# A change to a kernel

A Trainium2 kernel in raw Bass. Each change is traced through the code before it is run; then its result is given, and at the end why.

## The inputs

From the reference program:

~~~python
kernel_name = 'mk_cond_resid_d2_seqx_r8_4d8286'
_drawn_inputs = setup_inputs
def setup_inputs(seed: int=0):
    np.random.seed(seed)
    _w = jnp.asarray
    def _rec_inputs():
        import jax
        import jax.numpy as jnp
        _rk = jax.random.key(seed)
        x = -0.000125 + 0.9999 * jax.random.normal(jax.random.fold_in(_rk, 1), (64, 32, 512), jnp.float32)
        _lenS = 32 - jax.random.randint(jax.random.fold_in(_rk, 7), (64,), 0, max(1, 32 // 4) + 1, jnp.int32)
        _lenS2 = 32 - jax.random.randint(jax.random.fold_in(_rk, 8), (64,), 0, max(1, 32 // 4) + 1, jnp.int32)
        itok_B_3_7 = jax.random.randint(jax.random.fold_in(_rk, 11), (64,), 3, 8, jnp.int32)
        itok_B_0_15 = jax.random.randint(jax.random.fold_in(_rk, 12), (64,), 0, 16, jnp.int32)
        return (x, itok_B_3_7, itok_B_0_15)
    x, itok_B_3_7, itok_B_0_15 = _rec_inputs()
    def _L0_cond_setup():
        import jax, jax.numpy as jnp
        import numpy as np
        MAX_LORAS, OUT, IN = (8, 512, 512)
        B, S = (4, 256)
        key = jax.random.key(seed)
        k1, k2, k3 = jax.random.split(key, 3)
        x = jax.random.normal(k1, (B, S, IN), dtype=jnp.float32)
        weight = jax.random.normal(k2, (MAX_LORAS, OUT, IN), dtype=jnp.float32) * 0.02
        adapter_ids = jax.random.randint(k3, (B,), 0, MAX_LORAS, dtype=jnp.int32)
        return {'x': x, 'weight': weight, 'adapter_ids': adapter_ids}
    _L0_cond_all = _L0_cond_setup()
    _L0_cond_in = {k: v for k, v in _L0_cond_all.items() if k in ('weight',)}
    del _L0_cond_all
    def _L1_cond_setup():
        import jax, jax.numpy as jnp
        import numpy as np
        B, C, T = (64, 32, 512)
        S, D = (16, 32)
        key = jax.random.key(seed)
        k1, k2, k3 = jax.random.split(key, 3)
        x = jax.random.normal(k1, (B, C, T), dtype=jnp.float32)
        condition = jax.random.randint(k2, (B,), 0, S, dtype=jnp.int64)
        bound = float(np.sqrt(6.0 / C))
        weights = jax.random.uniform(k3, (S, C, D), dtype=jnp.float32, minval=-bound, maxval=bound)
        return {'x': x, 'condition': condition, 'weights': weights}
    _L1_cond_all = _L1_cond_setup()
    _L1_cond_in = {k: v for k, v in _L1_cond_all.items() if k in ('weights',)}
    del _L1_cond_all
    return {'x': x, 'itok_B_3_7': itok_B_3_7, 'itok_B_0_15': itok_B_0_15, 'L0_cond_weight': _L0_cond_in['weight'], 'L1_cond_weights': _L1_cond_in['weights']}
def setup_inputs(seed=0):
    import zlib
    import numpy as np
    out = dict(_drawn_inputs(seed))
    spreads = {}
    factors = {}
    for name, (base, spread) in spreads.items():
        noise = np.random.default_rng([zlib.crc32(name.encode()), seed]).standard_normal(out[name].shape)
        drawn = base * np.exp(spread * noise) if base else spread * noise
        out[name] = jnp.asarray(drawn.astype(out[name].dtype))
    for name, factor in factors.items():
        out[name] = (out[name] * factor).astype(out[name].dtype)
    return out
~~~

## The kernel

This version passes the check below.

~~~python
from contextlib import ExitStack
import concourse.bass as bass
import numpy as np
from concourse import mybir
F32 = mybir.dt.float32
BF16 = mybir.dt.bfloat16
F32R = mybir.dt.float32r
I32 = mybir.dt.int32
ALU = mybir.AluOpType
AX = mybir.AxisListType
ENG = mybir.EngineType
P = 128
BATCH, CH, STEPS = 64, 32, 512
ADAPTERS, CONDS = 8, 16
ROWS = BATCH * CH
SLOTS = P // CH
CHUNKS = STEPS // P
NAT = BATCH // SLOTS
MIN_TILES = BATCH // SLOTS
MAX_TILES = (BATCH + ADAPTERS * (SLOTS - 1)) // SLOTS
ALL_SLOTS = MAX_TILES * SLOTS
U_COLS = ROWS + (SLOTS - 1) * CH
U_BANKS = 4
W_RING = 4
U_RING = 3
Z_RING = 8
Z_BANKS = 4
WARM_UP = 7
TRIO = (NAT - 3, NAT - 2, NAT - 1)
TO_DVE = (10, 11)
TO_ACT = tuple(n for n in range(TRIO[0]) if n not in TO_DVE)
BY_BOTH = 2
BY_POOL = (0, 1, 2, 4, 6, 8, 9, 10, 12, 15)
BY_DVE = tuple(range(BY_BOTH)) + tuple(n for n in range(NAT) if n not in BY_POOL)
EYE_AFTER, ROWS_AFTER = 3, 6
FIRST_AFTER = 13
HI_AFTER = {9: 2}
LO_BY_POOL, LO_BY_DVE = (0, 2), (1, 3)
H_ALL = 0
H_SLOT = H_ALL + BATCH
H_ADAPTER = H_SLOT + ALL_SLOTS
H_ROW = H_ADAPTER + 1
H_BATCH = H_ROW + 1
H_END = H_BATCH + 1
T_EYE = 0
T_W1 = T_EYE + CH
T_COND = T_W1 + CONDS * CH
T_END = T_COND + BATCH
M_START, M_PLACE, M_NEXT, M_WIDTH = 0, 1, 2, 4
def build(nc, x, head, tab, w0, out):
    with ExitStack() as ctx:
        def sb(name, shape, dt=F32):
            return ctx.enter_context(nc.sbuf_tensor(name, shape, dt))
        def ps(name, shape):
            return ctx.enter_context(nc.psum_tensor(name, shape, F32))
        def sem(name):
            return ctx.enter_context(nc.semaphore(name))
        x_all = sb("x_all", [P, NAT, STEPS])
        blocks = sb("blocks", [P, NAT, P])
        u_raw = sb("u_raw", [P, CHUNKS, U_COLS])
        u_hi = sb("u_hi", [P, U_RING, STEPS], F32R)
        u_lo = sb("u_lo", [P, U_RING, STEPS], F32R)
        w_raw = sb("w_raw", [P, W_RING, CHUNKS * STEPS])
        w_hi = sb("w_hi", [P, W_RING, CHUNKS * STEPS], F32R)
        w_lo = sb("w_lo", [P, W_RING, CHUNKS * STEPS], F32R)
        z_tile = sb("z_tile", [P, Z_RING, STEPS])
        head_sb = sb("head_sb", [BATCH, H_END], I32)
        eye_sb = sb("eye_sb", [P, P])
        tab_sb = sb("tab_sb", [P, T_END])
        act_dummy = sb("act_dummy", [1, 1])
        col_32 = sb("col_32", [BATCH, 1], BF16)
        zero = sb("zero", [1, 1], I32)
        key_own = sb("key_own", [BATCH, 1])
        key_all = sb("key_all", [BATCH, BATCH])
        before = sb("before", [BATCH, BATCH], BF16)
        n_later = sb("n_later", [BATCH, 1])
        pos = sb("pos", [BATCH, 1])
        pos_row = sb("pos_row", [1, BATCH], I32)
        onehot = sb("onehot", [BATCH, ADAPTERS], BF16)
        below = sb("below", [BATCH, ADAPTERS])
        tiles = sb("tiles", [BATCH, ADAPTERS], I32)
        present = sb("present", [BATCH, ADAPTERS])
        pads = sb("pads", [BATCH, ADAPTERS])
        terms = sb("terms", [BATCH, 3, ADAPTERS])
        n_pads = sb("n_pads", [BATCH, 1])
        n_below = sb("n_below", [BATCH, 1])
        place = sb("place", [BATCH, 1])
        id_own = sb("id_own", [BATCH, 1])
        in_slot = sb("in_slot", [BATCH, ALL_SLOTS], BF16)
        at_place = sb("at_place", [BATCH, ADAPTERS], BF16)
        cols = sb("cols", [BATCH, 4], BF16)
        spare = sb("spare", [1, ALL_SLOTS])
        bases = sb("bases", [1, ALL_SLOTS])
        out_row = sb("out_row", [1, ALL_SLOTS], I32)
        meta = sb("meta", [1, MAX_TILES, M_WIDTH], I32)
        risen = sb("risen", [1, MAX_TILES])
        used = sb("used", [1, ADAPTERS], I32)
        totals = sb("totals", [1, 2], I32)
        lowest = sb("lowest", [1, 1], I32)
        u_ps = [ps(f"u_ps{i}", [P, STEPS]) for i in range(U_BANKS)]
        z_ps = [ps(f"z_ps{i}", [P, STEPS]) for i in range(2)]
        rows_ps = ps("rows_ps", [P, STEPS])
        slots_ps = ps("slots_ps", [P, STEPS])
        head_landed = sem("head_landed")
        eye_zeroed = sem("eye_zeroed")
        eye_made = sem("eye_made")
        tab_landed = sem("tab_landed")
        tab_copied = sem("tab_copied")
        x_landed = [sem(f"x_landed{n}") for n in range(TRIO[1])]
        x_half_landed = [[sem(f"x_half_landed{h}_{n}") for n in TRIO[1:]] for h in range(2)]
        chunk_landed = [sem(f"chunk_landed{c}") for c in range(CHUNKS)]
        weight_landed = [sem(f"weight_landed{k}") for k in range(ADAPTERS)]
        blocks_zeroed = sem("blocks_zeroed")
        pool_block = sem("pool_block")
        dve_block = sem("dve_block")
        trio_ready = sem("trio_ready")
        act_half_moved = sem("act_half_moved")
        dve_half_moved = sem("dve_half_moved")
        u_lo_half = sem("u_lo_half")
        u_hi_chunk = sem("u_hi_chunk")
        u_hi_rest = sem("u_hi_rest")
        first_lo = sem("first_lo")
        col_set = sem("col_set")
        zero_set = sem("zero_set")
        table_step = sem("table_step")
        before_ready = sem("before_ready")
        pos_ps_ready = sem("pos_ps_ready")
        pos_ready = sem("pos_ready")
        onehot_ready = sem("onehot_ready")
        counts_ready = sem("counts_ready")
        cols_ready = sem("cols_ready")
        rows_ready = sem("rows_ready")
        lowest_ready = sem("lowest_ready")
        used_ready = sem("used_ready")
        meta_ready = sem("meta_ready")
        u_ready = sem("u_ready")
        act_moved = sem("act_moved")
        dve_moved = sem("dve_moved")
        raw_end_zeroed = sem("raw_end_zeroed")
        eye_added = sem("eye_added")
        w_hi_ready = sem("w_hi_ready")
        w_split = sem("w_split")
        u_hi_ready = sem("u_hi_ready")
        u_split = sem("u_split")
        z_ready = sem("z_ready")
        z_copied = sem("z_copied")
        z_stored = [sem(f"z_stored{i}") for i in range(Z_RING)]
        pool_stored = sem("pool_stored")
        ended = sem("ended")
        def head_f(start, width=1, rows=BATCH):
            return head_sb[0:rows, start:start + width].bitcast(F32)
        def head_i(start, width=1, rows=BATCH):
            return head_sb[0:rows, start:start + width]
        def fours(engine, row, at, largest, count=SLOTS):
            _, values = nc.values_load_multi_w_load_instructions(
                row[0:1, at:at + count], engines=[engine], min_val=0, max_val=largest,
                skip_runtime_bounds_check_because="made on the chip from counts of the 64 batches")
            return values
        def idle_load(eng):
            eng.wait_ge(zero_set, 1)
            eng.value_load(zero[0:1, 0:1], min_val=0, max_val=0)
        def total(eng, at, least, largest):
            return eng.value_load(totals[0:1, at:at + 1], min_val=least, max_val=largest)
        def new_place(eng, t):
            return eng.value_load(meta[0:1, t - 1, M_NEXT:M_NEXT + 1], min_val=0, max_val=ADAPTERS - 1)
        def chunk(c):
            return slice(c * STEPS, (c + 1) * STEPS)
        def chunk_of(parts, k, c):
            return parts[:, k, chunk(c)] if isinstance(k, int) else parts[:, bass.ds(k % W_RING, 1), chunk(c)].squeeze(1)
        def by_chunk(ap):
            return ap.rearrange("p (c m) -> p c m", m=P)
        cond_row = tab_sb[0:1, T_COND:T_END].bitcast(I32)
        def conds(n, which, count=1):
            return fours(which, cond_row, SLOTS * n, CONDS - 1, SLOTS * count)
        def two_conds(n, which, first):
            return fours(which, cond_row, SLOTS * n + first, CONDS - 1, SLOTS // 2)
        def ones(shape, dt=F32):
            return nc.const_aps.tensor(1.0, shape, dt)
        def diagonal_slot(n, engine, j, cond, source):
            rows = slice(j * CH, (j + 1) * CH)
            weights = tab_sb[source, T_W1:T_COND].rearrange("p (s d) -> p s d", d=CH)
            return engine.tensor_tensor(blocks[rows, n, rows], weights[:, bass.ds(cond, 1), :].squeeze(1),
                                        tab_sb[source, T_EYE:T_EYE + CH], ALU.add)
        def halves(h):
            return slice(h * CHUNKS // 2, (h + 1) * CHUNKS // 2)
        def trio_bank(i, h):
            return ((z_ps[1], slots_ps, rows_ps), [u_ps[n % U_BANKS] for n in TRIO])[h][i]
        def places(which, n):
            return fours(which, pos_row, SLOTS * n, ROWS - CH)
        def moved_half(copy, i, h, at):
            for j in range(SLOTS):
                last = copy(u_raw[:, halves(h), bass.ds(at[j], CH)],
                            by_chunk(trio_bank(i, h)[:])[:, halves(h), j * CH:(j + 1) * CH])
            return last
        def z_bank(t):
            return (z_ps[0], z_ps[1], u_ps[0], u_ps[1])[t % Z_BANKS]
        def columns(h):
            return slice(h * STEPS // 2, (h + 1) * STEPS // 2)
        def numbers(which, t, count=1):
            row = fours(which, meta[:].rearrange("o t m -> o (t m)"), M_WIDTH * t, ROWS - CH, M_WIDTH * count)
            return [(row[i], nc.s_assert_within(row[i + M_NEXT], 0, ADAPTERS - 1))
                    for i in range(0, M_WIDTH * count, M_WIDTH)]
        def moved_before(n):
            return (TO_ACT if n in TO_ACT else TO_DVE).index(n) + 1
        prog = ctx.enter_context(nc.Block())
        @prog.sync
        def _(sp):
            sp.dma_start(head_sb[:], head).then_inc(head_landed, 16)
            def load_x(n):
                sp.dma_start(x_all[:, n, :], x[n * P:(n + 1) * P, :]).then_inc(x_landed[n], 16)
            def load_w(k):
                which = sp.value_load(used[0:1, k:k + 1], min_val=0, max_val=ADAPTERS - 1)
                for h in range(2):
                    half = slice(h * CHUNKS // 2 * STEPS, (h + 1) * CHUNKS // 2 * STEPS)
                    sp.dma_start(w_raw[:, k, half],
                                 w0[bass.ds(which, 1), :, half].rearrange("a p n -> p (a n)")
                                 ).then_inc(weight_landed[k], 16)
            for n in range(FIRST_AFTER):
                load_x(n)
            sp.wait_ge(lowest_ready, 1)
            which = sp.value_load(lowest[0:1, 0:1], min_val=0, max_val=ADAPTERS - 1)
            def load_chunk(c):
                sp.dma_start(w_raw[:, 0, chunk(c)],
                             w0[bass.ds(which, 1), :, chunk(c)].rearrange("a p n -> p (a n)")
                             ).then_inc(chunk_landed[c], 16)
            load_chunk(0)
            load_chunk(1)
            for n in range(FIRST_AFTER, TRIO[1]):
                load_x(n)
            load_chunk(2)
            for h in range(2):
                for i, n in enumerate(TRIO[1:]):
                    sp.dma_start(x_all[:, n, columns(h)], x[n * P:(n + 1) * P, columns(h)]
                                 ).then_inc(x_half_landed[h][i], 16)
            load_chunk(3)
            sp.wait_ge(used_ready, 1)
            n_used = total(sp, 1, 1, ADAPTERS)
            def load_from(k):
                with sp.If(n_used > k):
                    load_w(k)
                    if k + 1 < W_RING:
                        load_from(k + 1)
                    sp.sem_inc(ended, 1)
            load_from(1)
            sp.wait_ge(meta_ready, 1)
            n_tiles = total(sp, 0, MIN_TILES, MAX_TILES)
            def store(t):
                to = fours(ENG.SP, out_row, SLOTS * t, (BATCH + ALL_SLOTS - 1) * CH)
                sp.wait_ge(z_copied, t + 1)
                for j in range(SLOTS if t + 1 < MIN_TILES else SLOTS // 2):
                    sp.dma_start(out[bass.ds(to[j], CH), :],
                                 z_tile[j * CH:(j + 1) * CH, t % Z_RING, :]).then_inc(z_stored[t % Z_RING], 16)
            def stored(last):
                for buf in range(Z_RING):
                    held = range(buf, last + 1, Z_RING)
                    by_pool = sum(t + 1 >= MIN_TILES for t in held)
                    sp.wait_ge(z_stored[buf], 16 * (SLOTS * len(held) - by_pool))
                sp.wait_ge(pool_stored, 16 * (last + 2 - MIN_TILES))
            def store_from(t):
                store(t)
                if t + 1 == MAX_TILES:
                    stored(t)
                    return
                with sp.If(n_tiles > t + 1):
                    store_from(t + 1)
                with sp.Else():
                    stored(t)
            for t in range(MIN_TILES - 1):
                store(t)
            store_from(MIN_TILES - 1)
        @prog.gpsimd
        def _(pool):
            nc.gpsimd.memset(zero[:], 0).then_inc(zero_set, 1)
            nc.gpsimd.memset(col_32[:], float(CH)).then_inc(col_set, 1)
            for q in range(4):
                nc.gpsimd.memset(blocks[:, q * NAT // 4:(q + 1) * NAT // 4, :], 0.0).then_inc(blocks_zeroed, 1)
                if q % 2 == 1:
                    idle_load(pool)
            def slot(n, j, cond):
                return diagonal_slot(n, nc.gpsimd, j, cond, slice(j * CH, (j + 1) * CH))
            def block(n):
                cond = conds(n, ENG.Pool)
                for j in range(SLOTS):
                    last = slot(n, j, cond[j])
                last.then_inc(pool_block, 1)
            def diagonal(k, first, last):
                squares = w_raw[:, k % W_RING, :].rearrange("p (m c) -> p m c", c=P)
                return squares[:, first * (CHUNKS + 1):(last - 1) * (CHUNKS + 1) + 1:CHUNKS + 1, :]
            def add_eye(k, first=0, last=CHUNKS):
                ident = eye_sb[:].unsqueeze(1).broadcast_to([P, last - first, P])
                at = diagonal(k, first, last)
                nc.gpsimd.tensor_tensor(at, at, ident, ALU.add).then_inc(eye_added, 1)
            def add_eyes(k):
                for c in range(CHUNKS):
                    add_eye(k, c, c + 1)
            pool.wait_ge(tab_landed, 16)
            cond = two_conds(0, ENG.Pool, 0)
            pool.wait_ge(blocks_zeroed, 4)
            slot(0, 0, cond[0])
            pool.wait_ge(tab_copied, 1)
            slot(0, 1, cond[1]).then_inc(pool_block, 1)
            cond = two_conds(1, ENG.Pool, 0)
            slot(1, 0, cond[0])
            slot(1, 1, cond[1]).then_inc(pool_block, 1)
            pool.wait_ge(tab_copied, SLOTS - 1)
            for n in BY_POOL[BY_BOTH:]:
                block(n)
            def eye_first(c):
                pool.wait_ge(chunk_landed[c], 16)
                add_eye(0, c, c + 1)
            def lo_first(c):
                pool.wait_ge(w_hi_ready, c + 1)
                nc.gpsimd.tensor_tensor(chunk_of(w_lo, 0, c), chunk_of(w_raw, 0, c),
                                        chunk_of(w_hi, 0, c).bitcast(F32), ALU.subtract).then_inc(w_split, 1)
            pool.wait_ge(eye_made, 1)
            pool.wait_ge(pool_block, len(BY_POOL))
            eye_first(0)
            eye_first(1)
            eye_first(2)
            lo_first(0)
            lo_first(2)
            eye_first(3)
            pool.wait_ge(meta_ready, 1)
            n_used = total(pool, 1, 1, ADAPTERS)
            pool.wait_ge(u_split, 1)
            def weights_from(k):
                with pool.If(n_used > k):
                    if k >= W_RING:
                        pool.wait_ge(w_split, CHUNKS * (k - W_RING + 1) - len(LO_BY_DVE))
                        pool.wait_ge(first_lo, len(LO_BY_DVE))
                        which = pool.value_load(used[0:1, k:k + 1], min_val=0, max_val=ADAPTERS - 1)
                        for h in range(2):
                            half = slice(h * CHUNKS // 2 * STEPS, (h + 1) * CHUNKS // 2 * STEPS)
                            pool.dma_start(w_raw[:, k % W_RING, half],
                                           w0[bass.ds(which, 1), :, half].rearrange("a p n -> p (a n)")
                                           ).then_inc(weight_landed[k], 16)
                    pool.wait_ge(weight_landed[k], 32)
                    add_eyes(k)
                    if k + 1 < ADAPTERS:
                        weights_from(k + 1)
                    pool.sem_inc(ended, 1)
            weights_from(1)
            n_tiles = total(pool, 0, MIN_TILES, MAX_TILES)
            def store_fourth_from(t):
                to = pool.value_load(out_row[0:1, SLOTS * t + SLOTS - 1:SLOTS * t + SLOTS], min_val=0,
                                     max_val=(BATCH + ALL_SLOTS - 1) * CH)
                pool.wait_ge(z_copied, t + 1)
                pool.dma_start(out[bass.ds(to, CH), :],
                               z_tile[P - CH:P, t % Z_RING, :]).then_inc(pool_stored, 16)
                if t + 1 == MAX_TILES:
                    return
                with pool.If(n_tiles > t + 1):
                    store_fourth_from(t + 1)
                    pool.sem_inc(ended, 1)
            store_fourth_from(MIN_TILES - 1)
            pool.sem_inc(ended, 1)
        @prog.scalar
        def _(act):
            act.dma_start(tab_sb[0:CH, :], tab).then_inc(tab_landed, 16)
            nc.scalar.copy(act_dummy[:], ones([1, 1]))
            act.wait_ge(tab_landed, 16)
            for j in range(1, SLOTS):
                nc.scalar.copy(tab_sb[j * CH:(j + 1) * CH, 0:T_COND], tab_sb[0:CH, 0:T_COND]
                               ).then_inc(tab_copied, 1)
            def make_eye():
                act.wait_ge(eye_zeroed, 1)
                for j in range(SLOTS):
                    rows = slice(j * CH, (j + 1) * CH)
                    last = nc.scalar.copy(eye_sb[rows, rows], tab_sb[0:CH, T_EYE:T_EYE + CH])
                last.then_inc(eye_made, 1)
            def out_of_psum(n):
                if n == 0:
                    act.wait_ge(pos_ready, 1)
                at = places(ENG.Activation, n)
                act.wait_ge(u_ready, n + 1)
                for j in range(SLOTS):
                    last = nc.scalar.copy(u_raw[:, :, bass.ds(at[j], CH)],
                                          by_chunk(u_ps[n % U_BANKS][:])[:, :, j * CH:(j + 1) * CH])
                last.then_inc(act_moved, 1)
            def hi_first(c):
                act.wait_ge(eye_added, c + 1)
                nc.scalar.copy(chunk_of(w_hi, 0, c), chunk_of(w_raw, 0, c)).then_inc(w_hi_ready, 1)
            def hi_of(t, k):
                with act.If(k > 0):
                    if t >= W_RING:
                        act.wait_ge(z_ready, t - W_RING + 1)
                    for c in range(CHUNKS):
                        act.wait_ge(eye_added, k * CHUNKS + (c + 1))
                        nc.scalar.copy(chunk_of(w_hi, k, c), chunk_of(w_raw, k, c)).then_inc(w_hi_ready, 1)
            def out_rows(t):
                return fours(ENG.Activation, out_row, SLOTS * t, (BATCH + ALL_SLOTS - 1) * CH)
            def z_out(t):
                act.wait_ge(z_ready, t + 1)
                if t >= Z_RING:
                    act.wait_ge(z_stored[t % Z_RING], 16 * SLOTS * (t // Z_RING))
                nc.scalar.copy(z_tile[:, t % Z_RING, :], z_bank(t)[:]).then_inc(z_copied, 1)
            def store_rest(t, to):
                act.wait_ge(z_copied, t + 1)
                for j in range(SLOTS // 2, SLOTS - 1):
                    act.dma_start(out[bass.ds(to[j], CH), :],
                                  z_tile[j * CH:(j + 1) * CH, t % Z_RING, :]).then_inc(z_stored[t % Z_RING], 16)
            def u_high(t, start):
                if t >= U_RING:
                    act.wait_ge(z_ready, t - U_RING + 1)
                nc.scalar.copy(by_chunk(u_hi[:, t % U_RING, :]), u_raw[:, :, bass.ds(start, P)]
                               ).then_inc(u_hi_ready, 1)
            def parts_ahead(t, start, new):
                if t + 2 < MAX_TILES:
                    u_high(t + 2, start)
                if t + 3 < MAX_TILES:
                    hi_of(t + 3, new)
                    return numbers(ENG.Activation, t + 3)[0]
                return None, None
            def step(t, start, new):
                ahead = parts_ahead(t, start, new)
                z_out(t)
                return ahead
            def step_from(t, start, new, to):
                z_out(t)
                ahead = parts_ahead(t, start, new)
                store_rest(t, to)
                if t + 1 == MAX_TILES:
                    return
                to = out_rows(t + 1)
                with act.If(n_tiles > t + 1):
                    step_from(t + 1, *ahead, to)
                    act.sem_inc(ended, 1)
            made = 0
            for n in TO_ACT:
                out_of_psum(n)
                if n == EYE_AFTER:
                    make_eye()
                while made < HI_AFTER.get(n, 0):
                    hi_first(made)
                    made += 1
                if n == TO_ACT[-2]:
                    at = fours(ENG.Activation, pos_row, SLOTS * TRIO[0], ROWS - CH, 3 * SLOTS)
                    hi_first(2)
            for i in range(2):
                act.wait_ge(trio_ready, i + 1)
                moved_half(nc.scalar.copy, i, 0, at[SLOTS * i:SLOTS * (i + 1)]).then_inc(act_half_moved, 1)
            act.wait_ge(raw_end_zeroed, 1)
            act.wait_ge(dve_moved, len(TO_DVE))
            act.wait_ge(act_moved, len(TO_ACT))
            act.wait_ge(act_half_moved, 2)
            act.wait_ge(dve_half_moved, 1)
            for c in range(CHUNKS // 2):
                nc.scalar.copy(u_hi[:, 0, c * P:(c + 1) * P], u_raw[:, c, 0:P]).then_inc(u_hi_chunk, 1)
            for i in (1, 2):
                act.wait_ge(trio_ready, 4 + i)
                moved_half(nc.scalar.copy, i, 1, at[SLOTS * i:SLOTS * (i + 1)]).then_inc(act_half_moved, 1)
            hi_first(CHUNKS - 1)
            act.wait_ge(meta_ready, 1)
            (_, new), (start, following) = numbers(ENG.Activation, 0, 2)
            act.wait_ge(act_half_moved, 4)
            act.wait_ge(dve_half_moved, 2)
            u_high(1, start)
            hi_of(1, new)
            hi_of(2, following)
            n_tiles = total(act, 0, MIN_TILES, MAX_TILES)
            (start, new), = numbers(ENG.Activation, 2)
            for t in range(MIN_TILES - 1):
                start, new = step(t, start, new)
            step_from(MIN_TILES - 1, start, new, out_rows(MIN_TILES - 1))
            act.sem_inc(ended, 1)
        @prog.vector
        def _(dve):
            v = nc.vector
            marked = [0]
            def mark(ins):
                marked[0] += 1
                ins.then_inc(table_step, 1)
                return marked[0]
            def after(step):
                dve.wait_ge(table_step, step)
            v.memset(u_raw[:, :, ROWS:U_COLS], 0.0).then_inc(raw_end_zeroed, 1)
            emptied = mark(v.memset(meta[:], 0))
            v.memset(eye_sb[:], 0.0).then_inc(eye_zeroed, 1)
            idle_load(dve)
            idle_load(dve)
            def slot(n, j, cond):
                return diagonal_slot(n, v, j, cond, slice(0, CH))
            def block(n):
                cond = conds(n, ENG.DVE)
                for j in range(SLOTS):
                    last = slot(n, j, cond[j])
                last.then_inc(dve_block, 1)
            dve.wait_ge(tab_landed, 16)
            cond = two_conds(0, ENG.DVE, 2)
            dve.wait_ge(head_landed, 16)
            mark(v.tensor_scalar(key_own[:], head_i(H_ADAPTER), float(BATCH), head_f(H_ROW), ALU.mult, ALU.add))
            keyed = mark(v.scalar_tensor_tensor(key_all[:], head_i(H_ALL, BATCH), float(BATCH), head_f(H_SLOT, BATCH),
                                                ALU.mult, ALU.add))
            adapter_no = head_f(H_SLOT, ADAPTERS)
            v.tensor_tensor(onehot[:], head_i(H_ADAPTER).broadcast_to([BATCH, ADAPTERS]), adapter_no, ALU.is_equal
                            ).then_inc(onehot_ready, 1)
            after(keyed)
            v.scalar_tensor_tensor(before[:], key_all[:], key_own[:], ones([BATCH, BATCH]), ALU.is_gt, ALU.mult,
                                   accum_out=n_later[:]).then_inc(before_ready, 1)
            dve.wait_ge(blocks_zeroed, 4)
            slot(0, 2, cond[0])
            slot(0, 3, cond[1]).then_inc(dve_block, 1)
            cond = two_conds(1, ENG.DVE, 2)
            dve.wait_ge(pos_ps_ready, 1)
            v.tensor_copy(pos_row[:], z_ps[0][0:1, 0:BATCH]).then_inc(pos_ready, 1)
            slot(1, 2, cond[0])
            slot(1, 3, cond[1]).then_inc(dve_block, 1)
            v.tensor_reduce(lowest[:], head_i(H_ALL, BATCH, 1), AX.X, ALU.min).then_inc(lowest_ready, 1)
            identified = mark(v.tensor_copy(id_own[:], head_i(H_ADAPTER)))
            mark(v.tensor_copy(cols[:, 2:3], head_f(H_BATCH)))
            after(identified)
            mark(v.tensor_scalar(below[:], adapter_no, id_own[:], None, ALU.is_lt))
            dve.wait_ge(before_ready, 1)
            placed = mark(v.tensor_scalar(pos[:], n_later[:], -1.0, float(BATCH - 1), ALU.mult, ALU.add))
            for n in BY_DVE[BY_BOTH:BY_BOTH + 3]:
                block(n)
            dve.wait_ge(counts_ready, 1)
            counts = z_ps[1][0:BATCH, 0:ADAPTERS]
            tiled = mark(v.tensor_scalar(tiles[:], counts, 1.0 / SLOTS, 0.5 - 0.5 / SLOTS, ALU.mult, ALU.add))
            seen = mark(v.tensor_scalar(present[:], counts, 0.0, None, ALU.is_gt))
            after(tiled)
            padded = mark(v.scalar_tensor_tensor(pads[:], tiles[:], float(SLOTS), counts, ALU.mult, ALU.subtract))
            mark(v.scalar_tensor_tensor(terms[:, 0, :], counts, 1.0, below[:], ALU.mult, ALU.mult,
                                        accum_out=n_below[:]))
            after(seen)
            mark(v.scalar_tensor_tensor(terms[:, 1, :], present[:], 1.0, below[:], ALU.mult, ALU.mult,
                                        accum_out=place[:]))
            after(padded)
            summed = mark(v.scalar_tensor_tensor(terms[:, 2, :], pads[:], 1.0, below[:], ALU.mult, ALU.mult,
                                                 accum_out=n_pads[:]))
            after(summed)
            mark(v.tensor_scalar(in_slot[:], head_f(H_SLOT, ALL_SLOTS), pos[:], n_pads[:], ALU.subtract, ALU.is_equal))
            mark(v.tensor_scalar(at_place[:], adapter_no, place[:], None, ALU.is_equal))
            mark(v.tensor_scalar(cols[:, 0:1], pos[:], float(CH), None, ALU.mult))
            mark(v.tensor_copy(cols[:, 1:2], place[:]))
            done = mark(v.tensor_scalar(cols[:, 3:4], pos[:], n_below[:], id_own[:], ALU.is_equal, ALU.mult))
            after(done)
            with nc.allow_low_precision(reason="small whole numbers"):
                v.tensor_reduce(totals[:, 0:1], tiles[0:1, :], AX.X, ALU.add).then_inc(cols_ready, 1)
                mark(v.tensor_reduce(totals[:, 1:2], present[0:1, :], AX.X, ALU.add))
            def out_of_psum(n, at):
                dve.wait_ge(u_ready, n + 1)
                for j in range(SLOTS):
                    last = v.tensor_copy(u_raw[:, :, bass.ds(at[j], CH)],
                                         by_chunk(u_ps[n % U_BANKS][:])[:, :, j * CH:(j + 1) * CH])
                last.then_inc(dve_moved, 1)
            def chunk_lo(k, c):
                v.tensor_tensor(chunk_of(w_lo, k, c), chunk_of(w_raw, k, c),
                                chunk_of(w_hi, k, c).bitcast(F32), ALU.subtract).then_inc(w_split, 1)
            def lo_of(k):
                with dve.If(k > 0):
                    for c in range(CHUNKS):
                        dve.wait_ge(w_hi_ready, k * CHUNKS + (c + 1))
                        chunk_lo(k, c)
            def u_low(t, start):
                dve.wait_ge(u_hi_ready, t)
                if t >= U_RING:
                    dve.wait_ge(z_ready, t - U_RING + 1)
                v.tensor_tensor(by_chunk(u_lo[:, t % U_RING, :]), u_raw[:, :, bass.ds(start, P)],
                                by_chunk(u_hi[:, t % U_RING, :].bitcast(F32)), ALU.subtract).then_inc(u_split, 1)
            def lo_first(c):
                dve.wait_ge(w_hi_ready, c + 1)
                v.tensor_tensor(chunk_of(w_lo, 0, c), chunk_of(w_raw, 0, c),
                                chunk_of(w_hi, 0, c).bitcast(F32), ALU.subtract).then_inc(first_lo, 1)
            block(BY_DVE[BY_BOTH + 3])
            dve.wait_ge(rows_ready, 1)
            v.tensor_copy(used[:], rows_ps[0:1, 64:64 + ADAPTERS]).then_inc(used_ready, 1)
            after(emptied)
            filled = mark(v.tensor_copy(meta[:, :, M_START:M_START + 2].rearrange("o t v -> o v t"),
                                        rows_ps[0:1, 0:2 * MAX_TILES].rearrange("o (v t) -> o v t", v=2)))
            spared = mark(v.scalar_tensor_tensor(spare[:], slots_ps[0:1, 0:ALL_SLOTS], 0.0,
                                                 head_f(H_SLOT, ALL_SLOTS, 1), ALU.is_equal, ALU.mult))
            based = mark(v.tensor_scalar(bases[:], slots_ps[0:1, 0:ALL_SLOTS], float(ROWS), None, ALU.add))
            after(filled)
            rose = mark(v.tensor_tensor(risen[:, 1:], meta[:, 1:, M_PLACE], meta[:, :MAX_TILES - 1, M_PLACE], ALU.is_gt))
            after(based)
            mark(v.scalar_tensor_tensor(out_row[:], spare[:], float(CH), bases[:], ALU.mult, ALU.add))
            after(rose)
            final = mark(v.tensor_tensor(meta[:, :MAX_TILES - 1, M_NEXT], meta[:, 1:, M_PLACE], risen[:, 1:], ALU.mult))
            after(final)
            v.memset(risen[:, 0:1], 0.0).then_inc(meta_ready, 1)
            for n in BY_DVE[BY_BOTH + 4:]:
                block(n)
            for n in TO_DVE:
                out_of_psum(n, places(ENG.DVE, n))
            lo_first(1)
            at_last, at_first = places(ENG.DVE, TRIO[2]), places(ENG.DVE, TRIO[0])
            raw, high = u_raw[:, :, 0:P], by_chunk(u_hi[:, 0, :])
            low = by_chunk(u_lo[:, 0, :])
            def low_half(h):
                return v.tensor_tensor(low[:, halves(h)], raw[:, halves(h)], high[:, halves(h)].bitcast(F32),
                                       ALU.subtract)
            dve.wait_ge(trio_ready, 3)
            moved_half(v.tensor_copy, 2, 0, at_last).then_inc(dve_half_moved, 1)
            dve.wait_ge(trio_ready, 4)
            moved_half(v.tensor_copy, 0, 1, at_first).then_inc(dve_half_moved, 1)
            dve.wait_ge(raw_end_zeroed, 1)
            dve.wait_ge(act_moved, len(TO_ACT))
            dve.wait_ge(dve_moved, len(TO_DVE))
            dve.wait_ge(act_half_moved, 2)
            dve.wait_ge(dve_half_moved, 1)
            dve.wait_ge(u_hi_chunk, CHUNKS // 2)
            low_half(0).then_inc(u_lo_half, 1)
            dve.wait_ge(act_half_moved, 4)
            dve.wait_ge(dve_half_moved, 2)
            v.tensor_copy(high[:, halves(1)], raw[:, halves(1)]).then_inc(u_hi_rest, 1)
            dve.wait_ge(u_hi_rest, 1)
            low_half(1).then_inc(u_split, 1)
            lo_first(3)
            (_, new), (start, following) = numbers(ENG.DVE, 0, 2)
            def step(t, now, new):
                u_low(t, now)
                if t + 1 < MAX_TILES:
                    ahead, = numbers(ENG.DVE, t + 1)
                    lo_of(new)
                    return ahead
            def step_from(t, now, new):
                with dve.If(n_tiles > t):
                    ahead = step(t, now, new)
                    if t + 1 < MAX_TILES:
                        step_from(t + 1, *ahead)
                    dve.sem_inc(ended, 1)
            lo_of(new)
            for t in range(1, MIN_TILES):
                start, following = step(t, start, following)
            n_tiles = total(dve, 0, MIN_TILES, MAX_TILES)
            step_from(MIN_TILES, start, following)
            dve.sem_inc(ended, 1)
        @prog.tensor
        def _(pe):
            def warm(times, columns):
                for _ in range(times):
                    nc.tensor.matmul(u_ps[U_BANKS - 1][:, 0:columns], ones([P, P], BF16), ones([P, columns], BF16))
            warm(WARM_UP, STEPS)
            pe.wait_ge(onehot_ready, 1)
            nc.tensor.matmul(z_ps[1][0:BATCH, 0:ADAPTERS], ones([BATCH, BATCH], BF16), onehot[:]).then_inc(counts_ready, 1)
            pe.wait_ge(col_set, 1)
            pe.wait_ge(before_ready, 1)
            nc.tensor.matmul(z_ps[0][0:1, 0:BATCH], col_32[:], before[:]).then_inc(pos_ps_ready, 1)
            def mix(n):
                pe.wait_ge(x_landed[n], 16)
                if n in BY_DVE:
                    pe.wait_ge(dve_block, BY_DVE.index(n) + 1)
                if n in BY_POOL:
                    pe.wait_ge(pool_block, BY_POOL.index(n) + 1)
                if n >= U_BANKS:
                    pe.wait_ge(act_moved if n - U_BANKS in TO_ACT else dve_moved, moved_before(n - U_BANKS))
                mixed(n, range(CHUNKS), u_ps[n % U_BANKS]).then_inc(u_ready, 1)
            def mixed(n, chunks, result):
                for c in chunks:
                    last = nc.tensor.matmul(result[:, c * P:(c + 1) * P],
                                            x_all[:, n, c * P:(c + 1) * P], blocks[:, n, :])
                return last
            def mix_trio():
                pe.wait_ge(meta_ready, 1)
                for i, n in enumerate(TRIO):
                    if i == 0:
                        pe.wait_ge(x_landed[n], 16)
                    else:
                        pe.wait_ge(x_half_landed[0][i - 1], 16)
                    if n in BY_DVE:
                        pe.wait_ge(dve_block, BY_DVE.index(n) + 1)
                    if n in BY_POOL:
                        pe.wait_ge(pool_block, BY_POOL.index(n) + 1)
                    mixed(n, range(CHUNKS // 2), trio_bank(i, 0)).then_inc(trio_ready, 1)
                for i, n in enumerate(TRIO):
                    held = n - U_BANKS
                    if i > 0:
                        pe.wait_ge(x_half_landed[1][i - 1], 16)
                    pe.wait_ge(act_moved if held in TO_ACT else dve_moved, moved_before(held))
                    mixed(n, range(CHUNKS // 2, CHUNKS), trio_bank(i, 1)).then_inc(trio_ready, 1)
            def rows():
                pe.wait_ge(cols_ready, 1)
                firsts = in_slot[:].rearrange("b (t j) -> b j t", j=SLOTS)[:, 0, :]
                for i in range(2):
                    nc.tensor.matmul(rows_ps[0:1, i * MAX_TILES:(i + 1) * MAX_TILES], cols[:, i:i + 1], firsts)
                nc.tensor.matmul(slots_ps[0:1, 0:ALL_SLOTS], cols[:, 2:3], in_slot[:])
                nc.tensor.matmul(rows_ps[0:1, 64:64 + ADAPTERS], cols[:, 3:4], at_place[:]).then_inc(rows_ready, 1)
            def place_of(t):
                return pe.value_load(meta[0:1, t, M_PLACE:M_PLACE + 1], min_val=0, max_val=ADAPTERS - 1)
            def product(t, k, between=None):
                if t > 0:
                    pe.wait_ge(w_hi_ready, (k + 1) * CHUNKS)
                    pe.wait_ge(u_hi_ready, t)
                if t >= Z_BANKS:
                    pe.wait_ge(z_copied, t - Z_BANKS + 1)
                u = t % U_RING
                def add(u_part, w_part, c, first=False, last=False):
                    return nc.tensor.matmul(z_bank(t)[:], u_part[:, u, c * P:(c + 1) * P], chunk_of(w_part, k, c),
                                            start=first, stop=last)
                if t == 0:
                    def low_made(c):
                        if c in LO_BY_DVE:
                            pe.wait_ge(first_lo, LO_BY_DVE.index(c) + 1)
                        else:
                            pe.wait_ge(w_split, LO_BY_POOL.index(c) + 1)
                    for c in range(2):
                        pe.wait_ge(u_hi_chunk, c + 1)
                        pe.wait_ge(w_hi_ready, c + 1)
                        add(u_hi, w_hi, c, first=(c == 0))
                    for c in range(2):
                        low_made(c)
                        add(u_hi, w_lo, c)
                    pe.wait_ge(u_lo_half, 1)
                    for c in range(2):
                        add(u_lo, w_hi, c)
                    pe.wait_ge(u_hi_rest, 1)
                    pe.wait_ge(w_hi_ready, CHUNKS - 1)
                    add(u_hi, w_hi, 2)
                    low_made(2)
                    add(u_hi, w_lo, 2)
                    pe.wait_ge(u_split, 1)
                    add(u_lo, w_hi, 2)
                    pe.wait_ge(w_hi_ready, CHUNKS)
                    add(u_hi, w_hi, 3)
                    add(u_lo, w_hi, 3)
                    low_made(3)
                    add(u_hi, w_lo, 3, last=True).then_inc(z_ready, 1)
                    return
                for c in range(CHUNKS):
                    add(u_hi, w_hi, c, first=(c == 0))
                pe.wait_ge(w_split, (k + 1) * CHUNKS - len(LO_BY_DVE))
                pe.wait_ge(first_lo, len(LO_BY_DVE))
                for c in range(CHUNKS):
                    add(u_hi, w_lo, c)
                found = between() if between else None
                pe.wait_ge(u_split, t + 1)
                for c in range(CHUNKS):
                    last = add(u_lo, w_hi, c, last=(c == CHUNKS - 1))
                last.then_inc(z_ready, 1)
                return found
            def product_from(t):
                product(t, place_of(t))
                if t + 1 == MAX_TILES:
                    return
                with pe.If(n_tiles > t + 1):
                    product_from(t + 1)
                    pe.sem_inc(ended, 1)
            warm(1, STEPS // 2)
            for n in range(TRIO[0]):
                mix(n)
                if n == ROWS_AFTER:
                    rows()
            mix_trio()
            second = place_of(1)
            product(0, 0)
            product(1, second)
            n_tiles = product(2, place_of(2), lambda: total(pe, 0, MIN_TILES, MAX_TILES))
            for t in range(3, MIN_TILES - 1):
                product(t, place_of(t))
            product_from(MIN_TILES - 1)
            pe.sem_inc(ended, 1)
def kernel(x, itok_B_3_7, itok_B_0_15, L0_cond_weight, L1_cond_weights):
    import concourse.bacc as bacc
    from concourse.bass_utils import run_bass_kernel_spmd
    x = np.ascontiguousarray(x)
    id0, id1 = np.asarray(itok_B_3_7), np.asarray(itok_B_0_15)
    batch = np.arange(BATCH, dtype=np.float32)
    head = np.zeros((BATCH, H_END), np.int32)
    head[:, H_ALL:H_ALL + BATCH], head[:, H_ADAPTER] = id0, id0
    head[:, H_SLOT:H_SLOT + ALL_SLOTS] = np.arange(ALL_SLOTS, dtype=np.float32).view(np.int32)
    head[:, H_ROW] = batch.view(np.int32)
    head[:, H_BATCH] = (CH * (batch - BATCH)).view(np.int32)
    tab = np.zeros((CH, T_END), np.float32)
    tab[:, T_EYE:T_EYE + CH] = np.eye(CH)
    tab[0, T_COND:T_END] = id1.astype(np.int32).view(np.float32)
    tab[:, T_W1:T_COND] = np.asarray(L1_cond_weights).transpose(1, 0, 2).reshape(CH, CONDS * CH)
    w0 = np.asarray(L0_cond_weight).transpose(0, 2, 1).reshape(ADAPTERS, CHUNKS, P, STEPS).transpose(0, 2, 1, 3)
    arrays = {
        "x": x.reshape(ROWS, STEPS),
        "head": head,
        "tab": tab,
        "w0": np.ascontiguousarray(w0).reshape(ADAPTERS, P, CHUNKS * STEPS),
    }
    nc = bacc.Bacc("TRN2", target_bir_lowering=False, num_devices=1)
    args = {n: nc.dram_tensor(n, a.shape, mybir.dt.from_np(a.dtype), kind="ExternalInput").ap()
            for n, a in arrays.items()}
    out = nc.dram_tensor("out", (ROWS + ALL_SLOTS * CH, STEPS), F32, kind="ExternalOutput").ap()
    build(nc, out=out, **args)
    done = run_bass_kernel_spmd(nc, [arrays], core_ids=[0])
    return done.results[0]["out"][:ROWS].reshape(BATCH, CH, STEPS)
~~~

## The check

Each version is built for the chip and then run in the instruction-level simulator with its race detector on. The run must end, and the outputs must be finite and agree with the reference within bounds. A version can fail by a data race, a semaphore race, a deadlock, NaN or inf, wrong values, a read of memory that it has not written, or a refusal by the build. The simulator fills memory that was never written with NaN and refuses most reads of bytes that still belong to an earlier tile.

## Change 1, to the kernel above

~~~diff
--- before.py
+++ after.py
@@ -47,6 +47,11 @@
 T_COND = T_W1 + CONDS * CH
 T_END = T_COND + BATCH
 M_START, M_PLACE, M_NEXT, M_WIDTH = 0, 1, 2, 4
+R_START = 0
+R_PLACE = R_START + MAX_TILES
+R_SLOT = R_PLACE + MAX_TILES
+R_USED = R_SLOT + ALL_SLOTS
+R_END = R_USED + ADAPTERS
 def build(nc, x, head, tab, w0, out):
     with ExitStack() as ctx:
         def sb(name, shape, dt=F32):
@@ -86,9 +91,10 @@
         n_below = sb("n_below", [BATCH, 1])
         place = sb("place", [BATCH, 1])
         id_own = sb("id_own", [BATCH, 1])
-        in_slot = sb("in_slot", [BATCH, ALL_SLOTS], BF16)
-        at_place = sb("at_place", [BATCH, ADAPTERS], BF16)
-        cols = sb("cols", [BATCH, 4], BF16)
+        first_col = sb("first_col", [BATCH, 1])
+        own_slot = sb("own_slot", [BATCH, 1])
+        own_first = sb("own_first", [BATCH, 1])
+        parts = sb("parts", [BATCH, R_END], BF16)
         spare = sb("spare", [1, ALL_SLOTS])
         bases = sb("bases", [1, ALL_SLOTS])
         out_row = sb("out_row", [1, ALL_SLOTS], I32)
@@ -507,11 +513,11 @@
             slot(1, 3, cond[1]).then_inc(dve_block, 1)
             v.tensor_reduce(lowest[:], head_i(H_ALL, BATCH, 1), AX.X, ALU.min).then_inc(lowest_ready, 1)
             identified = mark(v.tensor_copy(id_own[:], head_i(H_ADAPTER)))
-            mark(v.tensor_copy(cols[:, 2:3], head_f(H_BATCH)))
             after(identified)
             mark(v.tensor_scalar(below[:], adapter_no, id_own[:], None, ALU.is_lt))
             dve.wait_ge(before_ready, 1)
             placed = mark(v.tensor_scalar(pos[:], n_later[:], -1.0, float(BATCH - 1), ALU.mult, ALU.add))
+            mark(v.tensor_scalar(first_col[:], n_later[:], -float(CH), float(CH * (BATCH - 1)), ALU.mult, ALU.add))
             for n in BY_DVE[BY_BOTH:BY_BOTH + 3]:
                 block(n)
             dve.wait_ge(counts_ready, 1)
@@ -528,12 +534,17 @@
             after(padded)
             summed = mark(v.scalar_tensor_tensor(terms[:, 2, :], pads[:], 1.0, below[:], ALU.mult, ALU.mult,
                                                  accum_out=n_pads[:]))
+            mark(v.tensor_scalar(own_first[:], pos[:], n_below[:], id_own[:], ALU.is_equal, ALU.mult))
             after(summed)
-            mark(v.tensor_scalar(in_slot[:], head_f(H_SLOT, ALL_SLOTS), pos[:], n_pads[:], ALU.subtract, ALU.is_equal))
-            mark(v.tensor_scalar(at_place[:], adapter_no, place[:], None, ALU.is_equal))
-            mark(v.tensor_scalar(cols[:, 0:1], pos[:], float(CH), None, ALU.mult))
-            mark(v.tensor_copy(cols[:, 1:2], place[:]))
-            done = mark(v.tensor_scalar(cols[:, 3:4], pos[:], n_below[:], id_own[:], ALU.is_equal, ALU.mult))
+            slotted = mark(v.tensor_tensor(own_slot[:], pos[:], n_pads[:], ALU.add))
+            mark(v.tensor_scalar(parts[:, R_USED:R_END], adapter_no, place[:], own_first[:], ALU.is_equal, ALU.mult))
+            after(slotted)
+            firsts = head_f(H_SLOT, ALL_SLOTS).rearrange("b (t j) -> b j t", j=SLOTS)[:, 0, :]
+            mark(v.tensor_scalar(parts[:, R_SLOT:R_USED], head_f(H_SLOT, ALL_SLOTS), own_slot[:], head_f(H_BATCH),
+                                 ALU.is_equal, ALU.mult))
+            mark(v.tensor_scalar(parts[:, R_START:R_PLACE], firsts, own_slot[:], first_col[:], ALU.is_equal, ALU.mult))
+            done = mark(v.tensor_scalar(parts[:, R_PLACE:R_SLOT], firsts, own_slot[:], place[:],
+                                        ALU.is_equal, ALU.mult))
             after(done)
             with nc.allow_low_precision(reason="small whole numbers"):
                 v.tensor_reduce(totals[:, 0:1], tiles[0:1, :], AX.X, ALU.add).then_inc(cols_ready, 1)
@@ -564,13 +575,13 @@
                                 chunk_of(w_hi, 0, c).bitcast(F32), ALU.subtract).then_inc(first_lo, 1)
             block(BY_DVE[BY_BOTH + 3])
             dve.wait_ge(rows_ready, 1)
-            v.tensor_copy(used[:], rows_ps[0:1, 64:64 + ADAPTERS]).then_inc(used_ready, 1)
+            v.tensor_copy(used[:], rows_ps[0:1, R_USED:R_END]).then_inc(used_ready, 1)
             after(emptied)
             filled = mark(v.tensor_copy(meta[:, :, M_START:M_START + 2].rearrange("o t v -> o v t"),
-                                        rows_ps[0:1, 0:2 * MAX_TILES].rearrange("o (v t) -> o v t", v=2)))
-            spared = mark(v.scalar_tensor_tensor(spare[:], slots_ps[0:1, 0:ALL_SLOTS], 0.0,
+                                        rows_ps[0:1, R_START:R_SLOT].rearrange("o (v t) -> o v t", v=2)))
+            spared = mark(v.scalar_tensor_tensor(spare[:], rows_ps[0:1, R_SLOT:R_USED], 0.0,
                                                  head_f(H_SLOT, ALL_SLOTS, 1), ALU.is_equal, ALU.mult))
-            based = mark(v.tensor_scalar(bases[:], slots_ps[0:1, 0:ALL_SLOTS], float(ROWS), None, ALU.add))
+            based = mark(v.tensor_scalar(bases[:], rows_ps[0:1, R_SLOT:R_USED], float(ROWS), None, ALU.add))
             after(filled)
             rose = mark(v.tensor_tensor(risen[:, 1:], meta[:, 1:, M_PLACE], meta[:, :MAX_TILES - 1, M_PLACE], ALU.is_gt))
             after(based)
@@ -671,11 +682,7 @@
                     mixed(n, range(CHUNKS // 2, CHUNKS), trio_bank(i, 1)).then_inc(trio_ready, 1)
             def rows():
                 pe.wait_ge(cols_ready, 1)
-                firsts = in_slot[:].rearrange("b (t j) -> b j t", j=SLOTS)[:, 0, :]
-                for i in range(2):
-                    nc.tensor.matmul(rows_ps[0:1, i * MAX_TILES:(i + 1) * MAX_TILES], cols[:, i:i + 1], firsts)
-                nc.tensor.matmul(slots_ps[0:1, 0:ALL_SLOTS], cols[:, 2:3], in_slot[:])
-                nc.tensor.matmul(rows_ps[0:1, 64:64 + ADAPTERS], cols[:, 3:4], at_place[:]).then_inc(rows_ready, 1)
+                nc.tensor.matmul(rows_ps[0:1, 0:R_END], ones([BATCH, 1], BF16), parts[:]).then_inc(rows_ready, 1)
             def place_of(t):
                 return pe.value_load(meta[0:1, t, M_PLACE:M_PLACE + 1], min_val=0, max_val=ADAPTERS - 1)
             def product(t, k, between=None):
~~~

### Trace

1. The diff, hunk by hunk.
   - Constants: `MAX_TILES` = (64+24)//4 = 22 and `ALL_SLOTS` = 88, so `R_START` 0, `R_PLACE` 22, `R_SLOT` 44, `R_USED` 132, `R_END` 140.
   - Buffers: `in_slot`, `at_place` and `cols` go; `first_col`, `own_slot`, `own_first` ([64,1] F32) and `parts` ([64,140] BF16) come.
   - DVE, early: the copy into `cols[:, 2:3]` goes; a marked write of `first_col` follows `placed`.
   - DVE, middle: `own_first` is written before `after(summed)`; `own_slot`, then the four column ranges of `parts`, come after it.
   - DVE, late: `used`, `meta`, `spare` and `bases` read `rows_ps` at the new columns; `slots_ps` is no longer read there.
   - PE: `rows()` becomes one matmul of ones [64,1] with `parts` into `rows_ps[0:1, 0:140]`.

2. Matmul shape. K = 64, one output row, 140 fp32 columns = 560 bytes, inside the 2 KiB bank of `rows_ps`. Both operands are BF16. The default flags start and end a group in one instruction, as for the four matmuls it replaces. Legal.

3. Values. Old start: `cols` 32·pos summed over the batch whose slot is 4t. New start: (slot == own_slot)·first_col, with first_col = -32·n_later + 2016 = 32·(63 - n_later) = 32·pos. For n_later = 63 this is 0, for n_later = 0 it is 2016 = 63·32, exact in BF16. Old membership was (slot - pos) == n_pads; new is slot == pos + n_pads. These are the same test on small whole numbers. `H_BATCH` holds 32·(b - 64), from -2048 to -32, also exact. An empty slot sums to zero (possibly signed), and `ALU.is_equal` with 0.0 still marks it spare. The used columns hold (adapter == place)·own_first, where own_first is the id of the first batch of its adapter; this equals the old product. No value fault if the reads are ordered.

4. PSUM banks. `slots_ps` is now first written by the trio's second tile, after `meta_ready`. `rows_ps` is overwritten by the third trio tile, also after `meta_ready`. The DVE's readers of `rows_ps` before that overwrite are `used`, `filled`, `spared` and `based`; `after(based)` precedes `meta_ready`, and the `used` copy is issued before those. The reuse stays behind `pe.wait_ge(meta_ready, 1)`.

5. Who writes `parts` before PE reads it? Four writes cover 0:22, 22:44, 44:132 and 132:140, all 140 columns. The last is `done`; `after(done)` precedes the reduction that increments `cols_ready`, and each earlier write is marked before `done`. PE waits `cols_ready`. Covered, no unwritten column.

6. Scalars. Each new `tensor_scalar` has two [64,1] pointers, both F32, including `head_f(H_BATCH)` by bitcast, so they share a dtype. All SBUF operands start at partition 0. `firsts` steps 4 elements along the free dimension. Nothing illegal shows.

7. Does `first_col` read a finished `n_later`? `dve.wait_ge(before_ready, 1)` stands directly above `placed`, so `n_later` has landed. `first_col` is itself read after `after(slotted)`, a far later count. Ordered.

8. Now `own_first`: `tensor_scalar(own_first[:], pos[:], n_below[:], id_own[:], ...)`. Relative marks around it: let `tiled` = m. Then `seen` = m+1; after `after(tiled)`, `padded` = m+2; the `terms[:, 0, :]` instruction with `accum_out=n_below[:]` = m+3; after `after(seen)`, the one with `accum_out=place[:]` = m+4; after `after(padded)`, `summed` = m+5; then `own_first` = m+6.

9. Which wait stands between the write of `n_below` and its read by `own_first`? The strongest wait issued by then is `after(padded)`, table_step ≥ m+2. The write of `n_below` raises the count to m+3. So the wait can be met before `n_below` has landed. `pos` and `id_own` have marks below m and are covered by `after(tiled)`; `n_below` is not.

10. Can queue order replace that wait? The Trainium skill's Vector engine page states that the drain between two Vector instructions does not make a same-engine read-after-write safe, naming a [P,1] statistic read as the next instruction's scalar operand. It also says one intervening instruction removed the stale read in the measurement, and here two stand between (`place` and `summed`). That is a measured timing effect, though; no wait in the code states the order. In the old code the same read of `n_below` was in the `cols[:, 3:4]` instruction, below `after(summed)` = m+5 ≥ m+3. The move took that instruction out from under its wait.

11. The reader of `own_first`: after `after(summed)` (m+5) come `slotted` = m+7 and then `tensor_scalar(parts[:, R_USED:R_END], adapter_no, place[:], own_first[:], ...)`. Its strongest wait is m+5, but `own_first` lands at m+6. `after(slotted)` would cover it, yet that line comes after the instruction. `place` (m+4) is covered. Thus a second read-after-write on SBUF has no ordering semaphore, with only the `own_slot` instruction between.

12. Does any other line order either pair? `table_step` is the only semaphore on these instructions, and no other DVE wait lies between `counts_ready` and `cols_ready`. Elsewhere this queue waits on its own results even across intervening work: `after(seen)` separates `seen` from its reader although two other instructions intervene, and `dve.wait_ge(u_hi_rest, 1)` guards a result of DVE itself. Nothing closes the two pairs.

13. The rest of the chain: `own_slot` reads `n_pads` after `after(summed)`, covered; R_SLOT, R_START and R_PLACE read `own_slot` after `after(slotted)`, covered. `totals` after `after(done)`, covered. The deleted copy between `identified` and `after(identified)` carried no wait. Mark numbers are taken from return values, so they shift consistently and no wait count becomes unreachable.

14. Weighing. Arithmetic, bank use and layout hold. Two unordered same-queue accesses remain: `n_below` into `own_first` (wait m+2 against write m+3), met first, and `own_first` into `parts[:, R_USED:R_END]` (wait m+5 against write m+6). Both are present on every schedule as missing order, whether or not a stale value is ever seen. The forecast is a report by the race detector on `n_below` or `own_first`; the remaining chance of a pass lies in the detector accepting the intervening Vector instructions as order.

Verdict before the run: it fails with a data race (chance of passing: 13 in 100).

### Result

The version failed with a data race.

~~~text
RaceCondition: Single-core race (core 0)
READ(n_below) without proper synchronization with prior op WRITE(n_below) which is DVE instruction #33, but this READ is only synchronized with DVE instructions through #32.
Prior Instruction I-4131 : DVE TensorScalarPtr out=[dt.float32@terms_set:[[24, 64], [1, 8]], dt.float32@n_below_set:[[1, 64], [1, 1]]] in=[dt.float32@z_ps1_set:[[512, 64], [1, 8]], 1, dt.float32@below_set:[[8, 64], [1, 8]]] op0=AluOpType.mult reverse0=False op1=AluOpType.mult reverse1=False apply_transpose=False is_tensor_scalar_addr=False is_scalar_tensor_tensor=True is_tensor_tensor_scan=False negate_second_output=False  update:S[table_step]++1
Current Instruction I-4136 : DVE TensorScalarPtr out=[dt.float32@own_first_set:[[1, 64], [1, 1]]] in=[dt.float32@pos_set:[[1, 64], [1, 1]], dt.float32@n_below_set:[[1, 64], [1, 1]], dt.float32@id_own_set:[[1, 64], [1, 1]]] op0=AluOpType.is_equal reverse0=False op1=AluOpType.mult reverse1=False apply_transpose=False is_tensor_scalar_addr=False is_scalar_tensor_tensor=False is_tensor_tensor_scan=False negate_second_output=False  update:S[table_step]++1
~~~

## Trying a fix

Step 9 found it: `after(padded)` reaches DVE instruction #32, the write of `n_below` (I-4131) is #33, and `own_first` (I-4136) reads it. Step 11's pair has the same slip. Both readers must go below waits covering their producers; moving them restores order without another wait.

~~~diff
--- before.py
+++ after.py
@@ -535,9 +535,9 @@
             summed = mark(v.scalar_tensor_tensor(terms[:, 2, :], pads[:], 1.0, below[:], ALU.mult, ALU.mult,
                                                  accum_out=n_pads[:]))
+            after(summed)
             mark(v.tensor_scalar(own_first[:], pos[:], n_below[:], id_own[:], ALU.is_equal, ALU.mult))
-            after(summed)
             slotted = mark(v.tensor_tensor(own_slot[:], pos[:], n_pads[:], ALU.add))
+            after(slotted)
             mark(v.tensor_scalar(parts[:, R_USED:R_END], adapter_no, place[:], own_first[:], ALU.is_equal, ALU.mult))
-            after(slotted)
             firsts = head_f(H_SLOT, ALL_SLOTS).rearrange("b (t j) -> b j t", j=SLOTS)[:, 0, :]
             mark(v.tensor_scalar(parts[:, R_SLOT:R_USED], head_f(H_SLOT, ALL_SLOTS), own_slot[:], head_f(H_BATCH),
~~~

`after(summed)` waits for m+5, past the `n_below` write at m+3. `own_first` stays m+6 and `slotted` m+7, so `after(slotted)` covers the read of `own_first`. No mark is added or lost, and `done` still follows every write of `parts`. No buffer grows. The remaining risk is a fault hidden by the first, in the strided `firsts` operand or the single matmul; the shapes and values work out, so a pass is likely. Chance of passing: 93 in 100.

The patched version passed the check.

The pass confirms that the reordered waits satisfy the check; the patched version was not run on a chip, and neither move was tested alone. The patch cures both pairs and keeps the single matmul. It gives up the placing of `own_first` ahead of `after(summed)`. To keep that, the mark of the `terms[:, 0, :]` instruction could be stored and waited on before `own_first`, with a further wait for the second pair.

## Why change 1 failed

A read on the Vector queue of what an earlier Vector instruction wrote needs a wait or an explicit drain between them; the wait must be one that cannot be met before that write is done, such as one that counts the increment of the producer, or of a later compute instruction on the same queue. The rule comes from the message, and the Trainium skill's Vector engine page agrees. Before the change, `after(summed)` protected the read of `n_below` in the `cols[:, 3:4]` instruction, and `own_first` did not exist. One intervening instruction removed the stale read in that page's measurement; two intervene before `own_first` and one before its reader, so harm on a chip is unclear.

The trace in hindsight. Steps 8 and 9 decided it, and the read that they foresaw is the one reported.

Step 6 is false in "Each new `tensor_scalar` has two [64,1] pointers": six are new, and `first_col` takes two immediates, `-float(CH)` and `float(CH * (BATCH - 1))`; the other five take pointers. Its legality finding stands.

The result settles step 10's doubt for the checker: two intervening Vector instructions did not count as order. Step 11's second pair is real by the counts, but the message does not name it; the patched version orders it too.

To carry over. When an instruction is added to the Vector queue, or moved above a semaphore wait there, recount every operand's producer, accumulator outputs included, against the strongest wait still in front of it. A wait placed for one operand may have been covering another.
